# A change to a kernel

A Trainium2 kernel in raw Bass. Each change is traced through the code before it is run; then its result is given, and at the end why.

## The inputs

From the reference program:

~~~python
kernel_name = 'mk_adaln_ffn_d1_seqx_r8_534d3f'
~~~

The reference program's inputs, by name, type and shape:

~~~text
x: float32 [128, 32, 512]
cond_512: float32 [128, 64]
L0_cond_weights: float32 [4, 32, 32, 3]
L0_cond_biases: float32 [4, 32]
L0_cond_mod_w: float32 [4, 32, 64]
L0_cond_mod_b: float32 [4, 32]
L0_ffn_gate_w: float32 [16, 512]
L0_ffn_bias: float32 [16]
L0_ffn_Wg: float32 [16, 256, 512]
L0_ffn_Wu: float32 [16, 256, 512]
L0_ffn_Wd: float32 [16, 512, 256]
L0_ffn_Sg: float32 [256, 512]
L0_ffn_Su: float32 [256, 512]
L0_ffn_Sd: float32 [512, 256]
~~~

## The kernel

This version passes the check below. Parts that the changes do not touch are left out, as marked.

~~~python
from contextlib import ExitStack
import concourse.bass as bass
from concourse import mybir
P = 128
F32 = mybir.dt.float32
F32R = mybir.dt.float32r
BF16 = mybir.dt.bfloat16
I32 = mybir.dt.int32
U32 = mybir.dt.uint32
ALU = mybir.AluOpType
ACT = mybir.ActivationFunctionType
AX_X = mybir.AxisListType.X
def mk_adaln_ffn(nc, x, style, cw, cb, mod_w, mod_b, gate_w, ebias, Wg, Wu, Wd, Sg, Su, Sd, out):
    B, C, L = x.shape
    NL, _, _, K = cw.shape
    SD = style.shape[1]
    E, I, H = Wg.shape
    TOPK = 4
    T = B * C
    G = T // P
    NB = P // C
    HC = H // P
# ... lines 23 to 25 left out
    assert 2 * MAXJOBS == T // P
    COLS = T // P
    PAD = 2 * P
# ... lines 29 to 34 stand in the diff
    WBANK = (2, 3, 6, 7, 0, 1)
    BK = (1 / 8, 3 / 8, 3 / 8, 1 / 8)
    UPK = tuple(2 * b for b in BK)
    x_rows = x.rearrange("b c l -> (b c) l")
    h_rows = nc.dram_tensor("h_rows", [T + PAD, H], F32, kind="Internal").ap()
    lists = nc.dram_tensor("lists", [P * E * COLS, 2], F32, kind="Internal").ap()
    with ExitStack() as ctx:
        def sb(name, shape, dt=F32):
            return ctx.enter_context(nc.sbuf_tensor(name, shape, dt))
        def sem(name):
            return ctx.enter_context(nc.semaphore(name))
        bank = [ctx.enter_context(nc.psum_tensor(f"bank{i}", [P, 512], F32)) for i in range(8)]
        ident = sb("ident", [P, P])
        tri = sb("tri", [P, P], BF16)
        ones = sb("ones", [P, P], BF16)
# ... lines 50 to 53 left out
        tok = sb("tok", [P, 1])
        tok_i = sb("tok_i", [P, 1], I32)
        pad_i = sb("pad_i", [P, 2], I32)
# ... lines 57 to 64 stand in the diff
        sty = sb("sty", [P, SD])
# ... lines 66 to 83 stand in the diff
        wup = [[sb(f"wup{b}_{x}", [P, HC, 2 * I], F32R) for x in ("hi", "lo")] for b in range(2)]
        wdn = [[sb(f"wdn{b}_{x}", [P, IC, H], F32R) for x in ("hi", "lo")] for b in range(2)]
# ... lines 86 to 98 stand in the diff
        z = sb("z", [P, 2, I])
        zt = [sb("zt_hi", [P, 2, IC, P], F32R), sb("zt_lo", [P, 2, IC, P], F32R)]
        logit = sb("logit", [P, E])
# ... lines 102 to 124 left out
        before = sb("before", [P, E + 1, E])
# ... lines 126 to 132 left out
        first = sb("first", [P, E + 1])
        beyond = sb("beyond", [P, E + 1])
        table = sb("table", [P, E + 1, 5], I32)
# ... lines 136 to 142 stand in the diff
        sid_next = sb("sid_next", [P, 1], I32)
        xg = sb("xg", [P, 2, H])
        yb = sb("yb", [P, 2, H])
        names = ("setup_loaded iota_done consts_done dve_step mats_ready modt_ready modt_copied "
                 "s_psum diag_t wts_hi wts_lo dem_psum sqrt_done scales_ready gate_t "
# ... lines 148 to 154 stand in the diff
                 "gather_id b_gathered0 b_gathered1 b_xt_t b_xt_hi b_xt_lo b_up b_sg b_z b_zt_t b_zt_hi b_zt_lo "
                 "b_down b_y scatter_id b_added0 b_added1 landed_pool landed_act landed_dve landed_pe landed_sp").split()
        S = {n: sem(n) for n in names}
# ... lines 158 to 160 left out
        def products(pe, hi, lo, hi_wait=None, lo_wait=None):
            for passes, wait in ((hi, hi_wait), (lo, lo_wait)):
                if wait is not None:
                    pe.wait_ge(*wait)
                for dst, a, b, start, stop in passes:
                    r = pe.matmul(dst, a, b, start=start, stop=stop)
            return r
        def in_passes(dst, fixed, data, fixed_first, first, last):
            order = (lambda f, x: (f, x)) if fixed_first else (lambda f, x: (x, f))
            hi = [(dst,) + order(f[a], x[0]) for f, x in zip(fixed, data) for a in range(2)]
            lo = [(dst,) + order(f[0], x[1]) for f, x in zip(fixed, data)]
            hi = [p + (first and n == 0, False) for n, p in enumerate(hi)]
            lo = [p + (False, last and n == len(lo) - 1) for n, p in enumerate(lo)]
            return hi, lo
# ... lines 175 to 177 left out
        def routed(eng, expert):
# ... lines 179 to 181 left out
            with eng.Fori(0, turns) as p:
                for u in range(2):
                    i = p * 2 + u
                    def one():
                        first = eng.value_load(table[0:1, bass.ds(i, 1), 2], min_val=0, max_val=JOBS)
                        end = eng.value_load(table[0:1, bass.ds(i, 1), 3], min_val=1, max_val=JOBS)
                        expert(i, first, end, 1 - u)
                    if u == 0:
                        one()
# ... lines 191 to 196 stand in the diff
            for l in range(NL):
                for b in range(NB):
                    sp.dma_start(wnat[C * b:C * b + C, l].rearrange("o i k -> o (i k)"),
                                 cw[l].rearrange("o i k -> o (i k)")).then_inc(S["setup_loaded"], 16)
            for b in range(NB):
                sp.dma_start(modb[C * b:C * b + C, :], mod_b.rearrange("l c -> c l"), allow_slow_non_contiguous=True).then_inc(S["setup_loaded"], 16)
                sp.dma_start(cbias[C * b:C * b + C, :], cb.rearrange("l c -> c l"), allow_slow_non_contiguous=True).then_inc(S["setup_loaded"], 16)
            sp.dma_start(modw[:], mod_w.rearrange("l c d -> (l c) d")).then_inc(S["setup_loaded"], 16)
            sp.dma_start(sty[:], style).then_inc(S["setup_loaded"], 16)
            sp.dma_start(gnat[:], gate_w).then_inc(S["setup_loaded"], 16)
            sp.dma_start(biasrow[:], ebias.rearrange("(a e) -> a e", a=1).broadcast_to([P, E])).then_inc(S["setup_loaded"], 16)
            sp.dma_start(wraw[:, 0:IC, :], Sg.rearrange("(m p) h -> p m h", p=P)).then_inc(S["raw_loaded"], 16)
            sp.dma_start(wraw[:, IC:, :], Su.rearrange("(m p) h -> p m h", p=P)).then_inc(S["raw_loaded"], 16)
            sp.dma_start(wdraw[:], Sd.rearrange("(m p) i -> p m i", p=P)).then_inc(S["raw_loaded"], 16)
            for g in range(2):
                sp.dma_start(xraw[:, g, :], x_rows[P * g:P * g + P, :]).then_inc(S[f"x_loaded{g}"], 16)
                sp.dma_start(xbase[:, g, :], x_rows[P * g:P * g + P, :]).then_inc(S[f"base_loaded{g}"], 16)
# ... lines 214 to 228 stand in the diff
                    if tail < 1:
                        sp.dma_start(xbase[:, 1 - par, :], x_rows[bass.ds(P * (g + 1), P), :]).then_inc(S[f"base_loaded{1 - par}"], 16)
            body(0, 0, 0, head=True)
# ... lines 232 to 238 left out
            sp.dma_start(xbase[:, 1, :], x_rows[P * (G - 1):P * G, :]).then_inc(S["base_loaded1"], 16)
            body(G - 1, 1, None, tail=1)
            body(G, 0, None, tail=2)
            sp.wait_ge(S["scattered0"], 16 * TOPK * (G // 2))
            sp.wait_ge(S["scattered1"], 16 * TOPK * (G // 2))
            sp.dma_start(all_lists[:], lists.rearrange("(p n) w -> p n w", p=P)).then_inc(S["lists_loaded"], 16)
            def load_expert(i):
                number = sp.value_load(table[0:1, bass.ds(i, 1), 0], min_val=0, max_val=E - 1)
                sp.dma_start(wraw[:, 0:IC, :], Wg[bass.ds(number, 1)].rearrange("a (m p) h -> p (a m) h", p=P)).then_inc(S["raw_loaded"], 16)
                sp.dma_start(wraw[:, IC:, :], Wu[bass.ds(number, 1)].rearrange("a (m p) h -> p (a m) h", p=P)).then_inc(S["raw_loaded"], 16)
                sp.dma_start(wdraw[:], Wd[bass.ds(number, 1)].rearrange("a (m p) i -> p (a m) i", p=P)).then_inc(S["raw_loaded"], 16)
            sp.wait_ge(S["w_t"], HC + IC)
            sp.wait_ge(S["table_ready"], 1)
# ... lines 252 to 259 left out
        def _(pool):
# ... lines 261 to 264 left out
            pool.memset(ident[:], 0.0).then_inc(S["iota_done"], 1)
            pool.memset(tri[:], 1.0).then_inc(S["iota_done"], 1)
            pool.memset(ones[:], 1.0).then_inc(S["iota_done"], 1)
# ... lines 268 to 272 left out
            pool.wait_ge(S["fill_written"], 16 * (PAD // P + 1))
# ... lines 274 to 276 left out
            def scatter(g, par):
                pool.wait_ge(S["place_ready"], g + 1)
                land(pool)
                for k in range(TOPK):
                    pool.indirect_dma_start(
                        out=lists, out_offset=bass.IndirectOffsetOnAxis(ap=place[:, par, k:k + 1], axis=0),
                        in_=entry[:, par, k, :], in_offset=None).then_inc(S[f"scattered{par}"], 16)
            with pool.Fori(0, G // 2) as it:
                for u in range(2):
# ... lines 286 to 293 stand in the diff
                pool.indirect_dma_start(out=xg[:, u, :], out_offset=None, in_=h_rows,
                                        in_offset=bass.IndirectOffsetOnAxis(ap=gid[:, u, :], axis=0)).then_inc(S[f"b_gathered{u}"], 16)
            start = column(0)
            for u in range(2):
                pool.tensor_copy(gid[:, u, :], all_ids[:, bass.ds(start + u, 1)]).then_inc(S["gather_id"], 1)
# ... lines 299 to 303 left out
            def add(u):
                pool.indirect_dma_start(out=out, out_offset=bass.IndirectOffsetOnAxis(ap=sid[:, u, :], axis=0),
                                        in_=yb[:, u, :], in_offset=None, compute_op=ALU.add).then_inc(S[f"b_added{u}"], 16)
# ... lines 307 to 314 left out
            def job(j, here, ahead):
                for u in range(2):
                    pool.wait_ge(S[f"b_gathered{u}"], 16 * (j + 1))
                    land(pool)
                    pool.tensor_copy(gid[:, u, :], all_ids[:, bass.ds(ahead + u, 1)]).then_inc(S["gather_id"], 1)
# ... lines 320 to 336 left out
            with pool.Fori(0, experts) as i:
                here, ahead = column(i), column(i + 1)
                first = pool.value_load(table[0:1, bass.ds(i, 1), 2], min_val=0, max_val=JOBS)
                last = pool.value_load(table[0:1, bass.ds(i, 1), 4], min_val=0, max_val=JOBS - 1)
                with pool.If(first < last):
                    with pool.Fori(first, last) as j:
                        at = in_lists((j - first) * 2 + here, 0, E * COLS - 4)
# ... lines 344 to 352 left out
        def _(act):
            def weights_hi(n, b, c):
                dst = wup[b][0][:, c, :] if c < HC else wdn[b][0][:, c - HC, :]
                act.wait_ge(S["w_t"], n * (HC + IC) + (c + 1))
# ... lines 357 to 392 stand in the diff
                if tail < 1:
                    act.wait_ge(S["l0_done"], g + 1)
                    first_in(g + 1, 1 - par, k[1])
                if tail < 2:
                    for ph in range(2):
                        act.wait_ge(S["l1_done"], g * 2 + (ph + 1))
# ... lines 399 to 417 stand in the diff
                        act.wait_ge(S["z_ready"], g - 1)
                    act.activation(sg[:, 0, :], bank[6][:, 0:I], ACT.Sigmoid).then_inc(S["sg_ready"], 1)
                if stage:
                    act.wait_ge(S["zt_t"], g)
                    act.activation(zt[0][:, 0].rearrange("p c t -> p (c t)"), bank[7][:, 0:I], ACT.Copy).then_inc(S["zt_hi"], 1)
# ... lines 423 to 432 stand in the diff
                        act.wait_ge(S["mask_ready"], g - 1)
                    act.activation(sig[:], logit[:], ACT.Sigmoid).then_inc(S["sig_ready"], 1)
            act.wait_ge(S["scales_ready"], 1)
# ... lines 436 to 445 left out
            def turned_in(j, u):
                act.wait_ge(S["b_xt_t"], j * 2 + (u + 1))
                act.activation(xt[0][:, u].rearrange("p c t -> p (c t)"), bank[4 + u][:], ACT.Copy).then_inc(S["b_xt_hi"], 1)
# ... lines 449 to 452 left out
            def job(j, ahead, b):
# ... lines 454 to 459 left out
                def z_in(u):
                    act.wait_ge(S["b_zt_t"], j * 2 + (u + 1))
                    act.activation(zt[0][:, u].rearrange("p c t -> p (c t)"), bank[2 + u][:, 0:I], ACT.Copy).then_inc(S["b_zt_hi"], 1)
# ... lines 463 to 480 left out
        def _(dve):
            count = [0]
            def link(ins):
                ins.then_inc(S["dve_step"], 1)
                count[0] += 1
                dve.wait_ge(S["dve_step"], count[0])
# ... lines 487 to 502 stand in the diff
            dve.tensor_scalar(region[:], iota_e[:], float(T), None, ALU.mult)
            link(dve.tensor_scalar(thresh[:], iota_e[:], float(JOB), None, ALU.mult))
            link(dve.tensor_copy(iota_bf[:], iota_b[:]))
# ... lines 506 to 508 left out
            dve.wait_ge(S["setup_loaded"], 16 * (NL * NB + 2 * NB + 4))
# ... lines 510 to 517 left out
            for n in range(K):
                for at, l, terms in plans:
                    if n < len(terms):
# ... lines 521 to 523 left out
                        else:
                            r = dve.scalar_tensor_tensor(out=mats[:, at, :], in0=w(l, k), scalar=c, in1=mats[:, at, :],
                                                         op0=ALU.mult, op1=ALU.add)
                link(r)
# ... lines 528 to 547 stand in the diff
            link(dve.reciprocal(d[:].rearrange("p l g -> p (l g)"), dv[:].rearrange("p l g -> p (l g)")))
            stt = dve.scalar_tensor_tensor
            stt(out=cA[:, 0, :], in0=d[:, 0, :], scalar=SCALE, in1=d[:, 1, :], op0=ALU.mult, op1=ALU.mult)
            stt(out=cA[:, 1, :], in0=s[:, 1, :], scalar=SCALE, in1=s[:, 2, :], op0=ALU.mult, op1=ALU.mult)
            stt(out=cA[:, 2, :], in0=d[:, 2, :], scalar=SCALE, in1=s[:, 3, :], op0=ALU.mult, op1=ALU.mult)
            dve.tensor_scalar(cA[:, 3, :], d[:, 3, :], SCALE, None, ALU.mult)
# ... lines 554 to 567 stand in the diff
                dst = wup[b][1][:, c, :] if c < HC else wdn[b][1][:, c - HC, :]
                hi = wup[b][0][:, c, :] if c < HC else wdn[b][0][:, c - HC, :]
                dve.wait_ge(S["w_hi"], n * (HC + IC) + (c + 1))
                dve.tensor_tensor(dst, bank[WBANK[c]][:], hi.bitcast(F32), ALU.subtract).then_inc(S["w_lo"], 1)
# ... lines 572 to 575 left out
            def step(ins):
                base[1] += 1
                ins.then_inc(S["dve_step"], 1)
                dve.wait_ge(S["dve_step"], base[0] + base[1] if base[2] is None else base[2] + base[1])
            def split(hi, lo, src, ready):
                ins = dve.tensor_copy(hi, src)
                ins.then_inc(ready, 1)
# ... lines 583 to 593 stand in the diff
                if tail < 1:
                    first_in(g + 1, 1 - par, None)
# ... lines 596 to 608 stand in the diff
                    step(dve.tensor_tensor(pos[:], bank[7][:, 0:E], region[:], ALU.add))
                    step(dve.tensor_tensor(hotpos[:], hot[:], pos[:].rearrange("p (a e) -> p a e", a=1).broadcast_to([P, TOPK, E]), ALU.mult))
# ... lines 611 to 614 left out
                    land(dve)
                    dve.tensor_tensor(place[:, par, :], lane_i[:], col_i[:], ALU.add).then_inc(S["place_ready"], 1)
# ... lines 617 to 625 stand in the diff
                    dve.tensor_tensor(z[:, 0, :], z[:, 0, :], bank[6][:, I:2 * I], ALU.mult).then_inc(S["z_ready"], 1)
                    dve.wait_ge(S["zt_hi"], g)
                    dve.tensor_tensor(zt[1][:, 0].rearrange("p c t -> p (c t)"), bank[7][:, 0:I],
                                      zt[0][:, 0].rearrange("p c t -> p (c t)").bitcast(F32), ALU.subtract).then_inc(S["zt_lo"], 1)
                    dve.wait_ge(S["logits_done"], g)
                    step(dve.tensor_copy(lpart[:], bank[0][:, E:2 * E]))
                    dve.tensor_tensor(logit[:], bank[0][:, 0:E], lpart[:], ALU.add).then_inc(S["logit_ready"], 1)
# ... lines 633 to 645 left out
                    if not (early and g < 3):
                        dve.wait_ge(S[f"scattered{1 - par}"], k * (16 * TOPK))
# ... lines 648 to 651 left out
                    dve.wait_ge(S[f"base_loaded{1 - par}"], (k + 1) * 16)
                    if not (early and g < 3):
                        dve.wait_ge(S[f"o_written{1 - par}"], k * 16)
                    dve.tensor_tensor(orow[:, 1 - par, :], xbase[:, 1 - par, :], bank[5][:], ALU.add).then_inc(S["o_ready"], 1)
            assert P * E * COLS == P << 9 and COLS * P == T and P == 1 << 7
            first_in(0, 0, None)
            layer0(0)
# ... lines 659 to 665 stand in the diff
                assert base[1] == per_group, base[1]
                body(it * 2 + 4, 0, it + 1)
# ... lines 668 to 673 left out
            rows = lambda a: a.rearrange("p (a e) -> p a e", a=1).broadcast_to([P, E + 1, E])
# ... lines 675 to 742 left out
            def expert(i, first, end, b):
                at = dve.value_load(table[0:1, bass.ds(i, 1), 1], min_val=0, max_val=(E - 1) * COLS)
# ... lines 745 to 751 left out
        def _(pe):
            pe.wait_ge(S["setup_loaded"], 16 * (NL * NB + 2 * NB + 4))
            pe.wait_ge(S["iota_done"], 9)
            pe.transpose(bank[6][0:SD, 0:P], modw[:], ident[:])
            pe.transpose(bank[6][0:SD, P:2 * P], sty[:], ident[:]).then_inc(S["modt_ready"], 1)
            pe.wait_ge(S["modt_copied"], 1)
            for l in range(NL):
# ... lines 759 to 784 stand in the diff
            def expert_passes(u, x, w, chunks, dst):
                return in_passes(dst, [[w[a][:, c, :] for a in range(2)] for c in range(chunks)],
# ... lines 787 to 795 left out
            def layer0(g):
                if isinstance(g, int) and g == 0:
                    pe.wait_ge(S["w_lo"], HC + IC)
                else:
# ... lines 800 to 810 stand in the diff
                if tail < 2:
                    if stage:
# ... lines 813 to 862 stand in the diff
                    elif not (early and g == 1):
                        pe.wait_ge(S["logit_ready"], g - 1)
# ... lines 865 to 871 left out
                    products(pe, *down(0, 0, bank[5][:]), (S["zt_hi"], g), (S["zt_lo"], g)).then_inc(S["down_done"], 1)
# ... lines 873 to 884 left out
            pe.matmul(bank[7][:, 0:E], ones[:], cum[:, G % 2, :], start=True, stop=True).then_inc(S["count_done"], 1)
# ... lines 886 to 937 left out
def kernel(**inputs):
# ... lines 939 to 948 left out
    B, C, L = inputs["x"].shape
# ... lines 950 to 953 left out
~~~

## The check

Each version is built for the chip and then run in the instruction-level simulator with its race detector on. The run must end, and the outputs must be finite and agree with the reference within bounds. A version can fail by a data race, a semaphore race, a deadlock, NaN or inf, wrong values, a read of memory that it has not written, or a refusal by the build. The simulator fills memory that was never written with NaN and refuses most reads of bytes that still belong to an earlier tile.

## Change 1, to the kernel above

~~~diff
--- before.py
+++ after.py
@@ -29,6 +29,10 @@
     TAPS = (3, 6, 3, 6)
     TAP0 = (0, 3, 9, 12)
     NT = sum(TAPS)
+    UP, SAME, DOWN, SQ = K, K + 1, K + 3, K + 7
+    NM = K + 7
+    Q = P // C
+    W = 2 * L // Q
     SCALE = 1.0 / float(C * K * K) ** 0.5
     assert L == 512 and H == L and C * NB == P and 2 * I == 512 and NL == 4 and K == 3
     JOBS = TOPK * T // JOB + E
@@ -57,8 +61,8 @@
         wnat = sb("wnat", [P, NL, C, K])
         mats = sb("mats", [P, NT + 4, C])
         wsq = sb("wsq", [P, NL, C, K])
-        diag = sb("diag", [P, NT + 4, NB, C])
-        cwt = [sb("cwt_hi", [P, NT, P], F32R), sb("cwt_lo", [P, NT, P], F32R)]
+        big = sb("big", [P, NM + 4, Q, C])
+        cwt = [sb("cwt_hi", [P, NM, P], F32R), sb("cwt_lo", [P, NM, P], F32R)]
         wsqt = sb("wsqt", [P, NL, P])
         modw = sb("modw", [P, SD])
         modwt = sb("modwt", [SD, NL, NB, C])
@@ -66,18 +70,19 @@
         styt = sb("styt", [SD, B])
         modb = sb("modb", [P, NL])
         cbias = sb("cbias", [P, NL])
-        s = sb("s", [P, NL, G])
-        s2 = sb("s2", [P, NL, G])
-        dv = sb("dv", [P, NL, G])
-        d = sb("d", [P, NL, G])
-        cA = sb("cA", [P, NL, G])
-        cB = sb("cB", [P, NL, G])
-        edge = sb("edge", [P, G])
+        s = sb("s", [P, NL, B])
+        s2 = sb("s2", [P, NL, B])
+        dv = sb("dv", [P, NL, B])
+        d = sb("d", [P, NL, B])
+        cA = sb("cA", [P, NL, B])
+        cB = sb("cB", [P, NL, B])
+        edge = sb("edge", [P, B])
+        own = sb("own", [P, 3, G])
         epsb = sb("epsb", [P, 1])
         biasrow = sb("biasrow", [P, E])
         gnat = sb("gnat", [E, H])
         gwt = sb("gwt", [P, HC, 2, E], F32R)
-        listinit = sb("listinit", [P, E * COLS, 2])
+        all_lists = sb("all_lists", [P, E * COLS, 2])
         zrow = sb("zrow", [P, H])
         wraw = sb("wraw", [P, 2 * IC, H])
         wdraw = sb("wdraw", [P, HC, I])
@@ -86,13 +91,14 @@
         xraw = sb("xraw", [P, 2, L])
         xbase = sb("xbase", [P, 2, L])
         x0 = [sb("x0_hi", [P, L + 2], F32R), sb("x0_lo", [P, L + 2], F32R)]
-        x1 = [sb("x1_hi", [P, L + 2], F32R), sb("x1_lo", [P, L + 2], F32R)]
-        x2 = [sb("x2_hi", [P, 2, L + 2], F32R), sb("x2_lo", [P, 2, L + 2], F32R)]
-        x3 = [sb("x3_hi", [P, 2, L + 2], F32R), sb("x3_lo", [P, 2, L + 2], F32R)]
-        t1 = sb("t1", [P, L])
-        t2 = sb("t2", [P, 2, L])
-        t3 = sb("t3", [P, 2, L])
-        hrow = sb("hrow", [P, 2, L])
+        x1p = sb("x1p", [P, 2, 2, L // 2], F32R)
+        x1 = sb("x1", [P, 2, NB, W], F32R)
+        x2 = [sb("x2_hi", [P, NB, W + 1], F32R), sb("x2_lo", [P, NB, W + 1], F32R)]
+        x3 = [sb("x3_hi", [P, NB, W + 2], F32R), sb("x3_lo", [P, NB, W + 2], F32R)]
+        t1 = sb("t1", [P, 2, L // 2])
+        t2 = sb("t2", [P, NB, W])
+        t3 = sb("t3", [P, NB, W + 1])
+        hrow = sb("hrow", [P, 2, NB, L // Q])
         orow = sb("orow", [P, 2, L])
         xt = [sb("xt_hi", [P, 2, HC, P], F32R), sb("xt_lo", [P, 2, HC, P], F32R)]
         sg = sb("sg", [P, 2, I])
@@ -136,7 +142,6 @@
         ahalf = sb("ahalf", [P, E // 2])
         pairs = sb("pairs", [P, 1])
         meta = sb("meta", [P, 3], I32)
-        all_lists = sb("all_lists", [P, E * COLS, 2])
         all_ids = sb("all_ids", [P, E * COLS], I32)
         gid = sb("gid", [P, 2, 1], I32)
         sid = sb("sid", [P, 2, 1], I32)
@@ -148,7 +153,7 @@
                  "raw_loaded w_t w_hi w_lo pads_zero fill_written "
                  "x_loaded0 x_loaded1 base_loaded0 base_loaded1 x0_hi x0_lo "
                  "l0_done l1_done l2_done l3_done t1_ready t2_ready t3_ready h_ready "
-                 "x1_ready x2_ready x3_ready xt_t xt_hi xt_lo up_done sg_ready z_ready "
+                 "x1_ready x1_stacked x2_ready x3_ready xt_t xt_hi xt_lo up_done sg_ready z_ready "
                  "logits_done sig_ready mask_ready prefix_done place_ready zt_t zt_hi zt_lo down_done "
                  "o_ready h_written0 h_written1 o_written0 o_written1 scattered0 scattered1 "
                  "lists_loaded count_done table_ready ids_ready logit_ready "
@@ -191,6 +196,9 @@
                     else:
                         with eng.If(i < experts):
                             one()
+        MATRICES = ((0, 0, K), (1, SAME, 2), (2, DOWN, 4), (None, UP, 1))
+        def of_matrices(src, at, m):
+            return big[:, at:at + m].rearrange("p t q c -> p (t q c)") if src is None else bank[src][:, 0:m * P]
         block = ctx.enter_context(nc.Block())
         @block.sync
         def _(sp):
@@ -214,15 +222,28 @@
             sp.wait_ge(S["consts_done"], 1)
             for n in range(PAD // P):
                 sp.dma_start(h_rows[T + P * n:T + P * n + P, :], zrow[:]).then_inc(S["fill_written"], 16)
-            sp.dma_start(lists.rearrange("(p n) w -> p n w", p=P), listinit[:]).then_inc(S["fill_written"], 16)
+            sp.dma_start(lists.rearrange("(p n) w -> p n w", p=P), all_lists[:]).then_inc(S["fill_written"], 16)
+            def stack(g):
+                sp.wait_ge(S["x1_ready"], g * 2 + 2)
+                if not (isinstance(g, int) and g == 0):
+                    sp.wait_ge(S["l1_done"], g * 2)
+                for q, (plane, src, dst) in enumerate(((1, 0, 1), (0, 0, 0), (1, 0, 0), (0, 1, 0))):
+                    n = W - src - dst
+                    for b in range(NB):
+                        sp.dma_start(x1[C * q:C * q + C, :, b, dst:dst + n].bitcast(F32),
+                                     x1p[C * b:C * b + C, :, plane, src:src + n].bitcast(F32)).then_inc(S["x1_stacked"], 16)
+            stack(0)
             def body(g, par, k, head=False, tail=0):
                 if tail < 2:
                     if tail < 1:
                         sp.wait_ge(S["x0_hi"], g + 1)
                         sp.wait_ge(S["x0_lo"], g + 1)
                         sp.dma_start(xraw[:, par, :], x_rows[bass.ds(P * (g + 2), P), :]).then_inc(S[f"x_loaded{par}"], 16)
+                        stack(g + 1)
                     sp.wait_ge(S["h_ready"], g + 1)
-                    sp.dma_start(h_rows[bass.ds(P * g, P), :], hrow[:, par, :]).then_inc(S[f"h_written{par}"], 16)
+                    for q in range(Q):
+                        sp.dma_start(h_rows[bass.ds(P * g, P), q * (L // Q):(q + 1) * (L // Q)].rearrange("(b c) w -> c b w", b=NB),
+                                     hrow[C * q:C * q + C, par]).then_inc(S[f"h_written{par}"], 16)
                 if not head:
                     sp.wait_ge(S["o_ready"], g)
                     sp.dma_start(out[bass.ds(P * (g - 1), P), :], orow[:, 1 - par, :]).then_inc(S[f"o_written{1 - par}"], 16)
@@ -286,8 +307,8 @@
                     scatter(it * 2 + u, u)
             pool.wait_ge(S["table_ready"], 1)
             pool.wait_ge(S["ids_ready"], 1)
-            pool.wait_ge(S["h_written0"], 16 * (G // 2))
-            pool.wait_ge(S["h_written1"], 16 * (G // 2))
+            pool.wait_ge(S["h_written0"], 16 * Q * (G // 2))
+            pool.wait_ge(S["h_written1"], 16 * Q * (G // 2))
             def column(i):
                 return pool.value_load(table[0:1, bass.ds(i, 1), 1], min_val=0, max_val=(E - 1) * COLS)
             def gather(u):
@@ -357,36 +378,33 @@
                 act.activation(dst, bank[WBANK[c]][:], ACT.Copy).then_inc(S["w_hi"], 1)
             act.wait_ge(S["dem_psum"], 1)
             act.wait_ge(S["consts_done"], 1)
-            act.activation(dv[:].rearrange("p l g -> p (l g)"), bank[5][:, 0:NL * G], ACT.Sqrt,
+            act.activation(dv[:].rearrange("p l g -> p (l g)"), bank[4][:, 0:NL * B], ACT.Sqrt,
                            scale=SCALE * SCALE, bias=epsb[:]).then_inc(S["sqrt_done"], 1)
-            for n in range(3):
-                act.wait_ge(S["diag_t"], n + 1)
-                dst = cwt[0][:, (0, 9, 12)[n]:(3, 12, 18)[n], :].rearrange("p t m -> p (t m)")
-                if n < 2:
-                    act.activation(dst, bank[n][:, 0:3 * P], ACT.Copy).then_inc(S["wts_hi"], 1)
-                else:
-                    act.activation(cwt[0][:, 12:15, :].rearrange("p t m -> p (t m)"), bank[2][:, 0:3 * P], ACT.Copy).then_inc(S["wts_hi"], 1)
-                    act.activation(cwt[0][:, 15:18, :].rearrange("p t m -> p (t m)"), bank[3][:, 0:3 * P], ACT.Copy).then_inc(S["wts_hi"], 1)
-            act.wait_ge(S["mats_ready"], 2)
-            act.activation(cwt[0][:, 3:9, :].rearrange("p t m -> p (t m)"),
-                           diag[:, 3:9].rearrange("p t b c -> p (t b c)"), ACT.Copy).then_inc(S["wts_hi"], 1)
+            for n, (src, at, m) in enumerate(MATRICES):
+                act.wait_ge(S["diag_t"], n + 1) if src is not None else act.wait_ge(S["mats_ready"], 2)
+                act.activation(cwt[0][:, at:at + m, :].rearrange("p t m -> p (t m)"), of_matrices(src, at, m),
+                               ACT.Copy).then_inc(S["wts_hi"], 1)
             act.wait_ge(S["gate_t"], 1)
             act.activation(gwt[:, :, 0, :], bank[6][:, 0:HC * E].rearrange("p (c e) -> p c e", c=HC), ACT.Copy).then_inc(S["wts_hi"], 1)
-            act.wait_ge(S["wts_hi"], 6)
+            act.wait_ge(S["wts_hi"], len(MATRICES) + 1)
             for c in range(HC + IC):
                 weights_hi(0, 0, c)
             def first_in(g, par, k):
                 act.wait_ge(S[f"x_loaded{par}"], 16 * (k + 1))
                 land(act)
-                act.activation(x0[0][:, 1:L + 1], xraw[:, par, :], ACT.Copy, scale=s[:, 0, bass.ds(g, 1)]).then_inc(S["x0_hi"], 1)
-            def evac(g, src, dst, l, done):
-                act.activation(dst, src, ACT.Identity, scale=cA[:, l, bass.ds(g, 1)], bias=cB[:, l, bass.ds(g, 1)]).then_inc(done, 1)
+                act.activation(x0[0][:, 1:L + 1], xraw[:, par, :], ACT.Copy, scale=own[:, 0, bass.ds(g, 1)]).then_inc(S["x0_hi"], 1)
+            def evac(g, samples, src, dst, l, done):
+                for n, b in enumerate(samples):
+                    r = act.activation(dst[:, n], src[:, n], ACT.Identity, scale=cA[:, l, bass.ds(g * NB + b, 1)],
+                                       bias=cB[:, l, bass.ds(g * NB + b, 1)])
+                r.then_inc(done, 1)
             def layer0(g):
                 act.wait_ge(S["l0_done"], g + 1)
                 if not (isinstance(g, int) and g == 0):
                     act.wait_ge(S["x1_ready"], g * 2)
                 land(act)
-                evac(g, bank[0][:], t1[:], 0, S["t1_ready"])
+                act.activation(t1[:], bank[0][:].rearrange("p (w two) -> p two w", two=2), ACT.Identity,
+                               scale=own[:, 1, bass.ds(g, 1)], bias=own[:, 2, bass.ds(g, 1)]).then_inc(S["t1_ready"], 1)
             def body(g, par, k, tail=0):
                 early = isinstance(g, int)
                 stage = not (early and g == 0)
@@ -399,19 +417,22 @@
                         if stage:
                             act.wait_ge(S["x2_ready"], g * 4 - 2 + 2 * ph)
                         land(act)
-                        evac(g, bank[1 + ph][:], t2[:, ph, :], 1, S["t2_ready"])
+                        evac(g, (2 * ph, 2 * ph + 1), bank[1 + ph][:].rearrange("p (b w) -> p b w", b=2),
+                             t2[:, 2 * ph:2 * ph + 2, :], 1, S["t2_ready"])
                 if stage:
                     act.wait_ge(S["xt_t"], g)
-                    act.activation(xt[0][:, 0].rearrange("p c t -> p (c t)"), bank[5][:], ACT.Copy).then_inc(S["xt_hi"], 1)
+                    act.activation(xt[0][:, 0].rearrange("p q (b c) -> p q b c", b=NB),
+                                   bank[5][:].rearrange("p (b q c) -> p q b c", b=NB, q=Q), ACT.Copy).then_inc(S["xt_hi"], 1)
+                if tail < 1:
+                    layer0(g + 1)
                 if tail < 2:
                     for ph in range(2):
                         act.wait_ge(S["l2_done"], g * 2 + (ph + 1))
                         if stage:
                             act.wait_ge(S["x3_ready"], g * 4 - 2 + 2 * ph)
                         land(act)
-                        evac(g, bank[3 + ph][:], t3[:, ph, :], 2, S["t3_ready"])
-                if tail < 1:
-                    layer0(g + 1)
+                        evac(g, (2 * ph, 2 * ph + 1), bank[3 + ph][:].rearrange("p (b w) -> p b w", b=2),
+                             t3[:, 2 * ph:2 * ph + 2, 1:W + 1], 2, S["t3_ready"])
                 if stage:
                     act.wait_ge(S["up_done"], g)
                     if not (early and g == 1):
@@ -423,10 +444,10 @@
                 if tail < 2:
                     act.wait_ge(S["l3_done"], g + 1)
                     if not (early and g < 2):
-                        act.wait_ge(S[f"h_written{par}"], k[0] * 16)
+                        act.wait_ge(S[f"h_written{par}"], k[0] * (16 * Q))
                         act.wait_ge(S["xt_t"], g - 1)
                     land(act)
-                    evac(g, bank[1][:], hrow[:, par, :], 3, S["h_ready"])
+                    evac(g, range(NB), bank[1][:].rearrange("p (b w) -> p b w", b=NB), hrow[:, par], 3, S["h_ready"])
                 if stage:
                     act.wait_ge(S["logit_ready"], g)
                     if not (early and g == 1):
@@ -487,16 +508,17 @@
             flat = lambda a: a.rearrange("p l i k -> p (l i) k")
             dve.memset(zrow[:], 0.0)
             dve.memset(epsb[:], 1e-8)
-            dve.memset(diag[:].rearrange("p t b c -> p (t b c)"), 0.0)
+            dve.memset(big[:].rearrange("p t b c -> p (t b c)"), 0.0)
             for a in range(2):
-                for t in (x0[a], x1[a]):
-                    dve.memset(t[:, 0:L + 2:L + 1].bitcast(F32), 0.0)
-                for t in (x2[a], x3[a]):
-                    dve.memset(t[:, :, 0:L + 2:L + 1].bitcast(F32), 0.0)
+                dve.memset(x0[a][:, 0:L + 2:L + 1].bitcast(F32), 0.0)
+                dve.memset(x1[:, a, :, 0:W:W - 1].bitcast(F32), 0.0)
+                dve.memset(x2[a][:, :, W:W + 1].bitcast(F32), 0.0)
+                dve.memset(x3[a][:, :, W + 1:W + 2].bitcast(F32), 0.0)
+            dve.memset(t3[:, :, 0:1], 0.0)
             link(dve.memset(cum[:].rearrange("p a e -> p (a e)"), 0.0))
             dve.wait_ge(S["iota_done"], 9)
-            link(dve.memset(listinit[:].rearrange("p n w -> p (n w)"), 0.0))
-            dve.tensor_copy(listinit[:, :, 0].rearrange("p (n a) -> p n a", a=2),
+            link(dve.memset(all_lists[:].rearrange("p n w -> p (n w)"), 0.0))
+            dve.tensor_copy(all_lists[:, :, 0].rearrange("p (n a) -> p n a", a=2),
                             pad_i[:].rearrange("p (n a) -> p n a", n=1).broadcast_to([P, E * COLS // 2, 2]))
             link(dve.tensor_copy(iota_e[:], iota_ei[:]))
             dve.tensor_copy(tok[:], tok_i[:])
@@ -528,20 +550,26 @@
             link(dve.tensor_tensor(wsq[:].rearrange("p l i k -> p (l i k)"), wnat[:].rearrange("p l i k -> p (l i k)"),
                                    wnat[:].rearrange("p l i k -> p (l i k)"), ALU.mult))
             link(dve.reduce_sum(mats[:, NT:NT + 4, :].rearrange("p l i -> p (l i)"), flat(wsq[:]), AX_X))
-            for b in range(NB):
-                r = dve.tensor_copy(diag[C * b:C * b + C, :, b, :], mats[C * b:C * b + C])
+            for q in range(Q):
+                rows = slice(C * q, C * q + C)
+                dve.tensor_copy(big[rows, 0:K, q, :], mats[rows, 0:K])
+                dve.tensor_copy(big[rows, SQ:SQ + 4, q, :], mats[rows, NT:NT + 4])
+                lo, hi = max(0, 2 * q - 4), min(Q, 2 * q + 2)
+                dve.tensor_copy(big[rows, UP, lo:hi, :], mats[rows, TAP0[1] + 4 - 2 * q + lo:TAP0[1] + 4 - 2 * q + hi])
+                for at, many, l, back in ((SAME, 2, 2, q), (DOWN, 4, 3, 2 * q + 1)):
+                    for m in range(many):
+                        lo, hi = max(0, back - Q * m), min(Q, back - Q * m + TAPS[l])
+                        if lo < hi:
+                            tap = TAP0[l] + Q * m - back
+                            r = dve.tensor_copy(big[rows, at + m, lo:hi, :], mats[rows, tap + lo:tap + hi])
             r.then_inc(S["mats_ready"], 2)
             dve.wait_ge(S["modt_ready"], 1)
             dve.tensor_copy(styt[:], bank[6][0:SD, P:2 * P])
             dve.tensor_copy(modwt[:], bank[6][0:SD, 0:P].rearrange("d (l a c) -> d l a c", l=NL, a=1).broadcast_to([SD, NL, NB, C])).then_inc(S["modt_copied"], 1)
             dve.wait_ge(S["s_psum"], 1)
-            for b in range(NB):
-                q = slice(C * b, C * b + C)
-                r = dve.tensor_tensor(s[q], bank[4][q].rearrange("p (l g r) -> p l g r", l=NL, r=NB)[:, :, :, b],
-                                      modb[q].rearrange("p (l a) -> p l a", a=1).broadcast_to([C, NL, G]), ALU.add)
-            link(r)
-            link(dve.tensor_tensor(s2[:].rearrange("p l g -> p (l g)"), s[:].rearrange("p l g -> p (l g)"),
-                                   s[:].rearrange("p l g -> p (l g)"), ALU.mult))
+            link(dve.tensor_tensor(s[:], bank[4][:].rearrange("p (l b) -> p l b", l=NL),
+                                   modb[:].rearrange("p (l a) -> p l a", a=1).broadcast_to([P, NL, B]), ALU.add))
+            link(dve.tensor_tensor(s2[:], s[:], s[:], ALU.mult))
             dve.wait_ge(S["diag_t"], 4)
             dve.tensor_copy(wsqt[:].rearrange("p l m -> p (l m)"), bank[5][:]).then_inc(S["modt_copied"], 1)
             dve.wait_ge(S["sqrt_done"], 1)
@@ -554,14 +582,18 @@
             dve.tensor_scalar(cB[:, 0, :], d[:, 1, :], cbias[:, 0:1], None, ALU.mult)
             dve.tensor_scalar(cB[:, 1, :], s[:, 2, :], cbias[:, 1:2], sum(UPK), ALU.mult, ALU.mult)
             dve.tensor_scalar(cB[:, 2, :], s[:, 3, :], cbias[:, 2:3], None, ALU.mult)
-            dve.tensor_scalar(cB[:, 3, :], ones[:, 0:G], cbias[:, 3:4], None, ALU.mult)
-            dve.tensor_scalar(edge[:], s[:, 2, :], cbias[:, 1:2], -UPK[0], ALU.mult, ALU.mult).then_inc(S["scales_ready"], 1)
-            for n, (src, at, m) in enumerate(((bank[0], 0, 3), (bank[1], 9, 3), (bank[2], 12, 3), (bank[3], 15, 3), (None, 3, 6))):
+            dve.tensor_scalar(cB[:, 3, :], ones[:, 0:B], cbias[:, 3:4], None, ALU.mult)
+            link(dve.tensor_scalar(edge[:], s[:, 2, :], cbias[:, 1:2], -UPK[0], ALU.mult, ALU.mult))
+            for b in range(NB):
+                rows = slice(C * b, C * b + C)
+                for n, a in enumerate((s, cA, cB)):
+                    r = dve.tensor_copy(own[rows, n, :], a[rows, 0, :].rearrange("p (g b) -> p g b", b=NB)[:, :, b])
+            r.then_inc(S["scales_ready"], 1)
+            for n, (src, at, m) in enumerate(MATRICES):
                 dve.wait_ge(S["wts_hi"], n + 1)
-                a = diag[:, 3:9].rearrange("p t b c -> p (t b c)") if src is None else src[:, 0:m * P]
-                dve.tensor_tensor(cwt[1][:, at:at + m, :].rearrange("p t m -> p (t m)"), a,
+                dve.tensor_tensor(cwt[1][:, at:at + m, :].rearrange("p t m -> p (t m)"), of_matrices(src, at, m),
                                   cwt[0][:, at:at + m, :].rearrange("p t m -> p (t m)").bitcast(F32), ALU.subtract).then_inc(S["wts_lo"], 1)
-            dve.wait_ge(S["wts_hi"], 6)
+            dve.wait_ge(S["wts_hi"], len(MATRICES) + 1)
             dve.tensor_tensor(gwt[:, :, 1, :], bank[6][:, 0:HC * E].rearrange("p (c e) -> p c e", c=HC),
                               gwt[:, :, 0, :].bitcast(F32), ALU.subtract).then_inc(S["wts_lo"], 1)
             def weights_lo(n, b, c):
@@ -583,11 +615,13 @@
                 return lambda n: (dve.wait_ge(ready, n), dve.tensor_tensor(lo, src, hi.bitcast(F32), ALU.subtract).then_inc(ready, 1))
             def first_in(g, par, k):
                 dve.wait_ge(S["x0_hi"], g + 1)
-                dve.scalar_tensor_tensor(out=x0[1][:, 1:L + 1], in0=xraw[:, par, :], scalar=s[:, 0, bass.ds(g, 1)],
+                dve.scalar_tensor_tensor(out=x0[1][:, 1:L + 1], in0=xraw[:, par, :], scalar=own[:, 0, bass.ds(g, 1)],
                                          in1=x0[0][:, 1:L + 1].bitcast(F32), op0=ALU.mult, op1=ALU.subtract).then_inc(S["x0_lo"], 1)
             def layer0(g):
                 dve.wait_ge(S["t1_ready"], g + 1)
-                split(x1[0][:, 1:L + 1], x1[1][:, 1:L + 1], t1[:], S["x1_ready"])(g * 2 + 1)
+                if not (isinstance(g, int) and g == 0):
+                    dve.wait_ge(S["x1_stacked"], g * (16 * Q * NB))
+                split(x1p[:, 0], x1p[:, 1], t1[:], S["x1_ready"])(g * 2 + 1)
             def body(g, par, k, tail=0):
                 early = isinstance(g, int)
                 stage = tail < 3 and not (early and g == 0)
@@ -596,13 +630,19 @@
                 if tail < 2:
                     for ph in range(2):
                         dve.wait_ge(S["t2_ready"], g * 2 + (ph + 1))
-                        at = t2[:, ph, 0:1] if ph == 0 else t2[:, ph, L - 1:L]
-                        step(dve.tensor_tensor(at, at, edge[:, bass.ds(g, 1)], ALU.add))
-                        split(x2[0][:, ph, 1:L + 1], x2[1][:, ph, 1:L + 1], t2[:, ph, :], S["x2_ready"])(g * 4 + (2 * ph + 1))
+                        two = slice(2 * ph, 2 * ph + 2)
+                        for q, w in ((0, 0), (Q - 1, W - 1)):
+                            at = t2[C * q:C * q + C, two, w]
+                            r = dve.tensor_tensor(at, at, edge[C * q:C * q + C, bass.ds(g * NB + 2 * ph, 2)], ALU.add)
+                        step(r)
+                        split(x2[0][:, two, 0:W], x2[1][:, two, 0:W], t2[:, two, :], S["x2_ready"])(g * 4 + (2 * ph + 1))
                 if stage:
                     dve.wait_ge(S["xt_hi"], g)
-                    dve.tensor_tensor(xt[1][:, 0].rearrange("p c t -> p (c t)"), bank[5][:],
-                                      xt[0][:, 0].rearrange("p c t -> p (c t)").bitcast(F32), ALU.subtract).then_inc(S["xt_lo"], 1)
+                    turned = lambda a: a[:, 0].rearrange("p q (b c) -> p q b c", b=NB)
+                    dve.tensor_tensor(turned(xt[1]), bank[5][:].rearrange("p (b q c) -> p q b c", b=NB, q=Q),
+                                      turned(xt[0]).bitcast(F32), ALU.subtract).then_inc(S["xt_lo"], 1)
+                if tail < 1:
+                    layer0(g + 1)
                 if not (early and g < 2):
                     dve.wait_ge(S["prefix_done"], g - 1)
                     dve.tensor_tensor(cum[:, 1 - par, :], cum[:, par, :], mask[:], ALU.add)
@@ -617,9 +657,13 @@
                 if tail < 2:
                     for ph in range(2):
                         dve.wait_ge(S["t3_ready"], g * 2 + (ph + 1))
-                        split(x3[0][:, ph, 1:L + 1], x3[1][:, ph, 1:L + 1], t3[:, ph, :], S["x3_ready"])(g * 4 + (2 * ph + 1))
-                if tail < 1:
-                    layer0(g + 1)
+                        two = slice(2 * ph, 2 * ph + 2)
+                        last = slice(P - C, P)
+                        samples = bass.ds(g * NB + 2 * ph, 2)
+                        step(dve.tensor_tensor(t3[last, two, 0], bank[1 + ph][last, 0:2], cA[last, 2, samples], ALU.mult))
+                        dve.tensor_tensor(t3[last, two, 0], t3[last, two, 0], cB[last, 2, samples], ALU.add)
+                        step(dve.memset(t3[last, two, W], 0.0))
+                        split(x3[0][:, two, 0:W + 1], x3[1][:, two, 0:W + 1], t3[:, two, :], S["x3_ready"])(g * 4 + (2 * ph + 1))
                 if stage:
                     dve.wait_ge(S["sg_ready"], g)
                     step(dve.tensor_tensor(z[:, 0, :], sg[:, 0, :], bank[6][:, 0:I], ALU.mult))
@@ -659,7 +703,7 @@
             for g in range(3):
                 body(g, g % 2, (g - 1) // 2)
             start, base[1] = base[0] + base[1], 0
-            per_group = 15
+            per_group = 19
             with dve.Fori(0, (G - 6) // 2) as it:
                 base[2] = it * (2 * per_group) + start
                 body(it * 2 + 3, 1, it + 1)
@@ -759,26 +803,25 @@
                 r = pe.matmul(bank[4][:, l * B:(l + 1) * B], modwt[:, l].rearrange("d a c -> d (a c)"), styt[:], start=True, stop=True)
             r.then_inc(S["s_psum"], 1)
             pe.wait_ge(S["mats_ready"], 2)
-            for dst, at, n, done in ((0, 0, 3, 1), (1, 9, 3, 1), (2, 12, 3, 0), (3, 15, 3, 1), (5, NT, 4, 1)):
+            for dst, at, n in [m for m in MATRICES if m[0] is not None] + [(5, SQ, 4)]:
                 for t in range(n):
-                    r = pe.transpose(bank[dst][:, P * t:P * t + P], diag[:, at + t].rearrange("p b c -> p (b c)"), ident[:])
-                if done:
-                    r.then_inc(S["diag_t"], 1)
+                    r = pe.transpose(bank[dst][:, P * t:P * t + P], big[:, at + t].rearrange("p q c -> p (q c)"), ident[:])
+                r.then_inc(S["diag_t"], 1)
             for c in range(HC):
-                r = pe.transpose(bank[6][:, c * E:(c + 1) * E], gnat[:, P * c:P * c + P], ident[0:E, 0:E])
+                r = pe.transpose(bank[6][:, c * E:(c + 1) * E], gnat[:, c:H:HC], ident[0:E, 0:E])
             r.then_inc(S["gate_t"], 1)
             pe.wait_ge(S["modt_copied"], 2)
             for l in range(NL):
-                r = pe.matmul(bank[5][:, l * G:(l + 1) * G], wsqt[:, l, :], s2[:, l, :], start=True, stop=True)
+                r = pe.matmul(bank[4][:, l * B:(l + 1) * B], wsqt[:, l, :], s2[:, l, :], start=True, stop=True)
             r.then_inc(S["dem_psum"], 1)
             def turn_weights(n, c):
                 if c == 0:
                     pe.wait_ge(S["raw_loaded"], n * 48 + 48)
                 for m in range(2 * IC if c < HC else HC):
-                    src = wraw[:, m, P * c:P * c + P] if c < HC else wdraw[:, m, P * (c - HC):P * (c - HC) + P]
+                    src = wraw[:, m, c:H:HC] if c < HC else wdraw[:, m, P * (c - HC):P * (c - HC) + P]
                     r = pe.transpose(bank[WBANK[c]][:, P * m:P * m + P], src, ident[:])
                 r.then_inc(S["w_t"], 1)
-            pe.wait_ge(S["wts_lo"], 6)
+            pe.wait_ge(S["wts_lo"], len(MATRICES) + 1)
             pe.wait_ge(S["sqrt_done"], 1)
             for c in range(HC + IC):
                 turn_weights(0, c)
@@ -800,11 +843,12 @@
                     pe.wait_ge(S["t1_ready"], g)
                 products(pe, *taps(bank[0][:], [(k, x0, k) for k in range(K)]),
                          (S["x0_hi"], g + 1), (S["x0_lo"], g + 1)).then_inc(S["l0_done"], 1)
-            E2, O2 = [[t[:, ph] for t in x2] for ph in range(2)]
-            E3, O3 = [[t[:, ph] for t in x3] for ph in range(2)]
-            def taps(dst, terms, first=True, last=True):
+            def taps(dst, terms):
                 return in_passes(dst, [[cwt[a][:, t, :] for a in range(2)] for t, _, _ in terms],
-                                 [[planes[a][:, at:at + L] for a in range(2)] for _, planes, at in terms], True, first, last)
+                                 [[planes[a][:, at:at + L] for a in range(2)] for _, planes, at in terms], True, True, True)
+            def columns(dst, terms):
+                return in_passes(dst, [[cwt[a][0:n, m, :] for a in range(2)] for m, n, _ in terms],
+                                 [[data(a) for a in range(2)] for _, _, data in terms], True, True, True)
             def body(g, par, tail=0):
                 early = isinstance(g, int)
                 stage = tail < 3 and not (early and g == 0)
@@ -813,50 +857,55 @@
                         pe.wait_ge(S["h_ready"], g)
                         pe.wait_ge(S["t2_ready"], g * 2)
                     for ph in range(2):
-                        products(pe, *taps(bank[1 + ph][:], [(TAP0[1] + 3 + ph - 1 - 2 * dk, x1, 1 + dk) for dk in (-1, 0, 1)]),
-                                 (S["x1_ready"], g * 2 + 1), (S["x1_ready"], g * 2 + 2)).then_inc(S["l1_done"], 1)
+                        both = slice(2 * ph, 2 * ph + 2)
+                        products(pe, *columns(bank[1 + ph][:].rearrange("p (b w) -> p b w", b=2),
+                                              [(UP, P, lambda a: x1[:, a, both, :])]),
+                                 (S["x1_stacked"], (g + 1) * (16 * Q * NB))).then_inc(S["l1_done"], 1)
                 if stage:
                     pe.wait_ge(S["h_ready"], g)
                     if not (early and g == 1):
                         pe.wait_ge(S["o_ready"], g - 1)
                     for c in range(HC):
-                        r = pe.transpose(bank[5][:, P * c:P * c + P], hrow[:, 1 - par, P * c:P * c + P], ident[:])
+                        r = pe.transpose(bank[5][:, P * c:P * c + P], hrow[:, 1 - par, c, :], ident[:])
                     r.then_inc(S["xt_t"], 1)
                 if not (early and g < 2):
                     pe.wait_ge(S["mask_ready"], g - 1)
                     pe.wait_ge(S["zt_lo"], g - 1)
                     pe.matmul(bank[7][:, 0:E], tri[:], mask[:], start=True, stop=False)
                     pe.matmul(bank[7][:, 0:E], ones[:], cum[:, par, :], start=False, stop=True).then_inc(S["prefix_done"], 1)
-                if tail < 2:
-                    if stage:
-                        pe.wait_ge(S["t3_ready"], g * 2)
-                    w0, w1, w2 = (TAP0[2] + n for n in range(3))
-                    even = taps(bank[3][:], [(w1, E2, 1)], last=False), taps(bank[4][:], [(w0, E2, 1), (w2, E2, 2)], last=False)
-                    odd = taps(bank[3][:], [(w0, O2, 0), (w2, O2, 1)], first=False), taps(bank[4][:], [(w1, O2, 1)], first=False)
-                    products(pe, even[0][0] + even[1][0], even[0][1] + even[1][1],
-                             (S["x2_ready"], g * 4 + 1), (S["x2_ready"], g * 4 + 2))
-                    products(pe, *odd[0], (S["x2_ready"], g * 4 + 3), (S["x2_ready"], g * 4 + 4)).then_inc(S["l2_done"], 1)
-                    products(pe, *odd[1]).then_inc(S["l2_done"], 1)
                 if tail < 1:
                     if not (early and g < 2):
                         pe.wait_ge(S["logit_ready"], g - 1)
                     layer0(g + 1)
+                if tail < 2:
+                    if stage:
+                        pe.wait_ge(S["t3_ready"], g * 2)
+                    for ph in range(2):
+                        both = slice(2 * ph, 2 * ph + 2)
+                        edge_hi, edge_lo = columns(bank[1 + ph][:, 0:2],
+                                                   [(SAME + 1, 2 * C, lambda a: x2[a][0:2 * C, both, 0])])
+                        hi, lo = columns(bank[3 + ph][:].rearrange("p (b w) -> p b w", b=2),
+                                         [(SAME, P, lambda a: x2[a][:, both, 0:W]),
+                                          (SAME + 1, 2 * C, lambda a: x2[a][0:2 * C, both, 1:W + 1])])
+                        products(pe, edge_hi + hi, edge_lo + lo, (S["x2_ready"], g * 4 + (2 * ph + 1)),
+                                 (S["x2_ready"], g * 4 + (2 * ph + 2))).then_inc(S["l2_done"], 1)
                 if stage:
                     if not (early and g == 1):
                         pe.wait_ge(S["z_ready"], g - 1)
                     products(pe, *up(0, 0, bank[6][:]), (S["xt_hi"], g), (S["xt_lo"], g)).then_inc(S["up_done"], 1)
                 if tail < 2:
                     pe.wait_ge(S["t2_ready"], g * 2 + 1)
-                    products(pe, *taps(bank[1][:], [(TAP0[3] + 2 * n, E3, n) for n in range(3)], last=False),
-                             (S["x3_ready"], g * 4 + 1), (S["x3_ready"], g * 4 + 2))
+                    hi, lo = columns(bank[1][:].rearrange("p (b w) -> p b w", b=NB),
+                                     [(DOWN + n, P if n < 3 else C,
+                                       lambda a, n=n: x3[a][0:P if n < 3 else C, :, n:n + W - 1:2]) for n in range(4)])
+                    products(pe, hi, [], (S["x3_ready"], g * 4 + 4))
                 if stage:
                     pe.wait_ge(S["z_ready"], g)
                     if not (early and g == 1):
                         pe.wait_ge(S["place_ready"], g - 1)
                     turn_z(0, bank[7]).then_inc(S["zt_t"], 1)
                 if tail < 2:
-                    products(pe, *taps(bank[1][:], [(TAP0[3] + 2 * n + 1, O3, n) for n in range(3)], first=False),
-                             (S["x3_ready"], g * 4 + 3), (S["x3_ready"], g * 4 + 4)).then_inc(S["l3_done"], 1)
+                    products(pe, [], lo).then_inc(S["l3_done"], 1)
                 if stage:
                     if tail < 1:
                         pe.wait_ge(S["t1_ready"], g + 2)
~~~

### Trace

1. Hunks in order.
 - Constants: `UP, SAME, DOWN, SQ`, `NM`, `Q`, `W`.
 - Buffers: `diag` becomes `big`. `cwt`, `s`..`cB`, `edge`, `x1`, `x2`, `x3`, `t1`, `t2`, `t3` and `hrow` are reshaped. `own` and `x1p` are new, and `listinit` is folded into `all_lists`.
 - Semaphores: `x1_stacked` is new.
 - Shared: `MATRICES` and `of_matrices`.
 - SP: `stack`, and four `h_rows` stores per group.
 - Pool: `h_written` waits times `Q`.
 - ACT: sqrt from bank 4, matrix copies, per-sample `evac`, `layer0` moved before t3.
 - DVE: memsets, `big` fills, `own`, edge columns, `layer0` moved, `per_group` 19.
 - PE: matrix transposes, strided gate and weight transposes, `columns`, order l1, l0, l2, l3.

2. Sizes. `bank[4][:, l * B:(l + 1) * B]` with NL = 4 fills at most 512 columns, and `sty` has 128 partitions, so B = 128. The four rows of `enumerate(((1, 0, 1), ...))` fit C = 32, so Q = NB = 4, W = 256, T = 4096, G = 32. COLS = 32 and E·COLS = 512, so E = 16. UP = 3, SAME = 4, DOWN = 6, SQ = 10, `big` has 14 planes.

3. Space in bytes per partition: `big` -4096, `cwt` -8192, six tables +9216, `edge` and `own` +768, `listinit` -4096, `x1`/`x1p` +8176, `x3` +32, `t3` +16. The net is +1824. The whole total cannot be formed.

4. Layer 1: does the tap index match the old one? `stack` places x[2w-1], x[2w], x[2w+1], x[2w+2] in row bands 0..3. For q=0, n = 255 and odd samples 0..254 go to columns 1..255. For q=3, even samples 1..255 go to 0..254. The two uncovered columns are zero from `x1[:, a, :, 0:W:W - 1]`. The old tap is 2+ph-2dk. With output 4w+r and dk = q-1-r//2 it becomes 4+r-2q, which is exactly `TAP0[1] + 4 - 2 * q + lo`. For q=0, r is 0..1 with taps 4,5; for q=3, r is 2..3 with taps 0,1.

5. Layer 2: `back` = q gives tap 4m+r-q, so column w, band q is position 4w+q+1. Position 0 belongs to band 3 at w=-1. Its term is `SAME + 1` on `x2[a][0:2 * C, both, 0]` with r = 0,1. It lands in `bank[1 + ph][:, 0:2]`, and DVE scales rows 96..127 into `t3[last, two, 0]`. Position 1024 (band 3, w=255) sits in `t3[..., W]` and is cleared. Bands 0..2 of column 0 keep the setup zero, so `x3` column 0 is defined.

6. Layer 3: the old tap t reads position 2w-2+t. `x3` column j, band r is position 4j-3+r, and j = 2v+n gives t = 4n-1+r-2q, matching `back` = 2q+1. The slice `n:n + W - 1:2` has 128 columns; for n=3 the last is 257, the zeroed `W + 1` of a 258-wide row. n=3 needs only r=0, q=3, hence K = C. The values agree.

7. Feature order: `hrow` band q, column v is feature 4v+q. The transpose of sample b puts (b,q,c) along bank 5, and `"p (b q c) -> p q b c"` makes chunk q hold features 4v+q. `gnat[:, c:H:HC]` and `wraw[:, m, c:H:HC]` match. `h_rows` receives band q at columns 128q, so gathered rows cut into contiguous chunks have the same order. The internal buffer hides the permutation.

8. Setup semaphores. `diag_t` gets four increments (three sourced matrices and SQ), and DVE waits 4. `wts_hi` and `wts_lo` reach 5, which is `len(MATRICES) + 1`. Bank 4 is reused for demodulation: PE waits `modt_copied` 2, which DVE raises after the linked read of bank 4 for `s` and the linked `s2`. `own` reads `cA` and `cB` after `link` on `edge`; ACT sees it through `scales_ready`. On DVE itself, the first `own` read follows `x0_hi`, raised by ACT after that.

9. Is `x1_stacked` ever met by foreign increments? One stack is 16 DMAs, 256. PE at group g waits 256(g+1); stack(g+1) starts only after `l1_done` 2g+2, so after that wait. g=0: 256; g=5: 1536; g=31: 8192. DVE `layer0(g)` waits 256g before overwriting `x1p`, and stack(g) needs `x1_ready` 2g+2, raised after it. The Trainium skill warns that DMAs sharing a semaphore mean nothing until the full count; only full counts are used.

10. `h_written`: four DMAs of 16 per group; ACT waits `k[0] * (16 * Q)`, Pool 64·16 = 1024. The next stores of that parity need `h_ready`, which follows ACT's wait.

11. Edge bank hazards. PE writes bank 1 after `x2_ready` 4g+1, which follows `t2_ready`, so ACT has left it. DVE reads it after `t3_ready`, which follows `l2_done`. PE's l3 overwrites bank 1 only after `x3_ready` 4g+4, after both edge reads. Bank 2 is next written by l1(g+1), behind `h_ready` g+1. No two engines meet there. Groups in banks 1 and 3 are interleaved, but per the Trainium skill `first_mm` clears only its own bank.

12. Row tiles: K = 128, 64 and 32 all start at partition 0, so they share row group 0 and are not different disjoint tiles. Edge moving operand [64, 2] and output [128, 2] agree. DVE operands of each new add start in one quadrant (0 or 96), and only one input is in PSUM. `xt` subtraction has three free dims, which a tensor_tensor layout holds.

13. Same-engine chains. In t3: `step` after the multiply, then the add, then `step` on the memset before `split`. The add carries no increment, but the waited memset comes after it on the in-order queue. t2's two edge adds end in one `step`. Steps: two for t2 as before, four new for t3, so 15+4 = 19, matching the assertion.

14. Deadlock. Body g: PE runs l1 (needs stack(g)), xt, prefix, l0(g+1), l2, up, l3. ACT runs x0, t2, xt_hi, t1, t3. DVE runs x0_lo, x2, xt_lo, x1p, place, x3. Each follows PE's order, except that DVE takes `x1p` before place while PE runs prefix before l0(g+1). SP blocks in stack(g+1) on `x1_ready` 2g+4, which needs l0(g+1), whose `xraw` was loaded in SP body g-1. At g=30 the last stack is 31; tail 1 issues none. Bank 0: PE's printed wait `t1_ready`, g+2 is kept from before. `logit_ready` g-1 precedes l0(g+1). No cycle appears.

15. `all_lists` as the fill source: Pool waits `fill_written` before scattering and SP waits the scatters before reloading, so the read precedes the rewrite. Middle loop lines of SP are left out.

16. Remaining doubt is float32r handling: `x1` is written by DMA under `bitcast(F32)` and read as float32r, and the moving patterns now step 2 and 257. Values are already rounded in `x1p`; the Trainium skill does not say of any rule against this. No fault was found. The riskiest new access is the DVE read of `bank[1 + ph]`, closed by `(S["x3_ready"], g * 4 + 4)`. The forecast is a pass.

Verdict before the run: it passes the check (chance of passing: 82 in 100).

### Result

The version deadlocked.

~~~text
DeadlockException: Deadlock detected!
simulate(): machine quiescent with 29 timeline(s) still parked — deadlock:
  core 0 I-1470: parked on SemWait { wait: SyncWait { sync_type: semaphore, id: 128, ant_name: Some("l1_done"), wait_mode: sem_ge_imm, wait_value: Some(63), wait_reg: None }, receive_overhead_ns: 4 }
  core 0 I-2758: parked on SemWait { wait: SyncWait { sync_type: semaphore, id: 132, ant_name: Some("t2_ready"), wait_mode: sem_ge_imm, wait_value: Some(63), wait_reg: None }, receive_overhead_ns: 7 }
  core 0 I-367: parked on SemWait { wait: SyncWait { sync_type: semaphore, id: 134, ant_name: Some("h_ready"), wait_mode: sem_ge_imm, wait_value: Some(32), wait_reg: None }, receive_overhead_ns: 0 }
[cut]
~~~

## Trying a fix

The printed part of the message shows three waits of group 31: ACT's `l1_done` 63 = 31*2+1, DVE's `t2_ready` 63, and SP's `h_ready` 32. The rest is cut. All three depend on PE's layer 1 of group 31, which needs `x1_stacked` 32*256 = 8192. SP already stands in `body(G - 1, 1, None, tail=1)`. Change 1 put `stack(g + 1)` under `if tail < 1`, beside the load of rows P*(g+2). For g=30 those rows lie past x, so SP's left-out call for group 30 likely has tail 1; the separate `xbase` load for G-1 points the same way. Then stack(31) is never issued, and the count stops at 31*256 = 7936. A repair must issue stack(G-1) once before body(G-1); beside that separate load, no row load is added.

~~~diff
--- before.py
+++ after.py
@@ -258,4 +258,5 @@
             body(G - 3, 1, None)
             body(G - 2, 0, None, tail=1)
+            stack(G - 1)
             sp.dma_start(xbase[:, 1, :], x_rows[P * (G - 1):P * G, :]).then_inc(S["base_loaded1"], 16)
             body(G - 1, 1, None, tail=1)
~~~

Stack(31) waits `x1_ready` 64 and `l1_done` 62, both raised in group 30's bodies before anything needs group 31's stack, so no cycle forms. Its 16 DMAs bring `x1_stacked` to exactly 8192. No buffer or other count changes. The remaining risk is a second fault in the last group from layer 1 on, in the expert phase with its permuted weights, or in the final comparison, none of which the run had reached. A pass is likely. Chance of passing: 85 in 100.

The patched version passed the check.

The pass confirms that the missing stack was the fault. SP's call for group 30 was left out of the listing and inferred before the patch; the patch prints it as `body(G - 2, 0, None, tail=1)`. The patched version was not run on a chip. The patch cures it: group 31's data and its 256 increments now arrive. Stack(31) comes after the waits for `h_ready` 31 and `o_ready` 30, while inside `body` a stack is issued before the `h_ready` wait.

## Why change 1 failed

A wait above the sum of all increments is never met. The rule comes from the code: `wait_ge` names a count, and SP's stacks are the only source of `x1_stacked`. A chip would hang as well, because the DMAs are never issued. Before the change, layer 1 read `x1` as DVE wrote it and PE waited on `x1_ready`, so the guard `if tail < 1` in SP's `body` cut off no work that layer 1 needed.

The trace in hindsight. Step 14 is where it went wrong: "At g=30 the last stack is 31; tail 1 issues none." Only its first half is false: it assumed that SP runs group 30 with `tail` 0 and that 31 is the first group with a tail. Step 9 listed "g=31: 8192" as a wait that is met without counting how many stacks are issued.

The printed code gave enough to doubt it. The `xraw` load under the same `if` starts at `P * (g + 2)`, which for g = 30 is 4096, the end of `x_rows`. A load two groups ahead and a stack one group ahead cannot share a last trip. Step 14 had the prefetch in view, in "`xraw` was loaded in SP body g-1", yet did not carry it to the end.

To carry over. When new work is put under a guard that was written for other work, such as a prefetch that ends earlier, run the first and last groups by hand and compare the increments issued in total with the largest value waited for.
